# A change to a kernel

A Trainium2 kernel in raw Bass. Each change is traced through the code before it is run; then its result is given, and at the end why.

## The inputs

From the reference program:

~~~python
kernel_name = 'mk_conv_seq_d2_conv_nchw64_r4_22c021'
~~~

The reference program's inputs, by name, type and shape:

~~~text
x: float32 [8, 16, 64, 64]
L0_conv_ln_w: float32 [16]
L0_conv_ln_b: float32 [16]
L0_conv_dw_w: float32 [16, 1, 3, 3]
L0_conv_dw_b: float32 [16]
L0_conv_eca_w1: float32 [1, 1, 3]
L0_conv_eca_w2: float32 [1, 1, 3]
L0_conv_eca_w3: float32 [1, 1, 3]
L0_conv_eca_wc: float32 [1, 3, 3]
L0_conv_wq: float32 [16, 16]
L0_conv_wk: float32 [16, 16]
L0_conv_wv: float32 [16, 16]
L0_conv_down_w: float32 [8, 1, 2, 2]
L0_conv_down_b: float32 [8]
L0_conv_sa_w: float32 [1, 16]
L0_conv_sa_b: float32 [1]
L0_conv_po_w: float32 [16, 16]
L0_conv_po_b: float32 [16]
L1_conv_w_off: float32 [27, 16, 3, 3]
L1_conv_b_off: float32 [27]
L1_conv_w: float32 [16, 16, 3, 3]
L1_conv_b: float32 [16]
L1_conv_gamma: float32 [16]
L1_conv_beta: float32 [16]
~~~

## The kernel

This version passes the check below. Parts that the changes do not touch are left out, as marked.

~~~python
from contextlib import ExitStack
import numpy as np
import concourse.bass as bass
from concourse import mybir
F32 = mybir.dt.float32
BF16 = mybir.dt.bfloat16
ALU = mybir.AluOpType
ACT = mybir.ActivationFunctionType
AX = mybir.AxisListType
B, C, H, W = 8, 16, 64, 64
HW = H * W
P = B * C
WS = 8
NWR = H // WS
# ... lines 15 to 17 left out
HE = H + SHIFT
K1 = WS * WS
K2 = (WS // 2) ** 2
CH = 512
NCH = HW // CH
RPC = CH // W
KK = 9
OC = 3 * KK
PAIRS = B // 2
# ... lines 27 to 29 left out
NBLK = -(-H // NR)
# ... lines 31 to 34 left out
GR = 2
STEPS, SPC = H // 2, RPC // 2
THIRD = KK // 3 * NR
BASES = H + 2
SB, NB = 11, 6
SW = SB * NB
STARTS = (0, 6, 17, 28, 39, 43)
NG, GX = 3, 21
# ... lines 43 to 46 left out
XROWS = H + 2 * PADR + 1
WRING, MIRROR = 9, MS - 1
AHEAD = 6
ARING = 7
AIN = 5
NEG_V = 5
# ... lines 53 to 55 left out
GROUP = 16
XPARTS = ((0, 1), (1, 2), (2, 4), (4, NCH))
XS = (H + 2) * (W + 2)
_WCOLS = [("wq", C), ("wk", C), ("wv", C), ("po", C), ("sa", 1), ("woff", KK * OC), ("w", KK * C),
# ... lines 60 to 62 left out
_CCOLS = [("bmask", B), ("bmod", PAIRS), ("kxadd", 1), ("wide", 7 * B), ("ident", P), ("eps_bn", 1), ("h0", B), ("h1", B), ("ec", C), ("spread", 4 * P), ("eps_ln", 1), ("bmt", P), ("osum", P),
          ("lim", 1), ("plus", 1), ("low", 1), ("high", 1), ("half", 2), ("negh", 2), ("xrow", SW), ("selx", PAIRS * P)]
_GCOLS = [("negx", 1), ("gxg", CH), ("gpick", PAIRS * OC), ("jabs", NBLK * NR), ("yabs", H * KK)]
# ... lines 66 to 76 left out
def constants():
# ... lines 78 to 96 left out
    place = np.concatenate([32 * g + np.arange(OC) for g in range(PAIRS)])
    ch = np.full(P, -1)
    ch[place] = np.arange(PAIRS * OC) % OC
    isx = (ch >= KK) & (ch < 2 * KK)
    put("kxadd", (isx * (ch % 3 - 1.0))[:, None].astype(np.float32))
    s = np.arange(CH) % W
    put_general("gxg", isx[:, None] * s[None].astype(np.float32))
    put_general("gpick", (p[:, None] == place[None]).astype(np.float32))
    put("lim", np.where(isx, XLIM, np.where((ch >= 0) & (ch < KK), float(BR), 1e9))[:, None].astype(np.float32))
    isy = (ch >= 0) & (ch < KK)
    put("low", np.where(isy, -1.0, 1e30)[:, None].astype(np.float32))
    put("high", np.where(isy, 2.0, 1e30)[:, None].astype(np.float32))
    put("plus", (BR - p // GROUP % MS * 1.0)[:, None])
# ... lines 110 to 116 left out
    used = (lane < NG * GX) * 1.0
# ... lines 118 to 126 left out
    y, k = np.meshgrid(np.arange(H), np.arange(KK), indexing="ij")
# ... lines 128 to 131 left out
def build(nc, x, wpack, rpack, boff, consts, gconsts, out):
    ctx = ExitStack()
    with ctx:
# ... lines 135 to 138 left out
        px_dram = nc.dram_tensor("px_scratch", (B, H, KK, W), F32, kind="Internal").ap()
        offd = nc.dram_tensor("offset_rows", (2, H, OC, PAIRS, SW), F32, kind="Internal").ap()
        splitd = nc.dram_tensor("split_rows", (4, 2, P, H + 4, W), BF16, kind="Internal").ap()
        vertd = nc.dram_tensor("vertical_rows", (2 * MS, H + 4, KK, PAIRS, SW), F32, kind="Internal").ap()
        x0t = sb("x0", [P, HW])
# ... lines 144 to 151 left out
        two = sb("two", [P, 2, 2 * CH])
        rs = two[:, 0, CH:CH + P * 2].rearrange("p (h a) -> p h a", h=2)
        small = sb("small", [P, 64])
        neg = sb("neg", [P, 2, CH], BF16)
        ecab = sb("ecab", [B, 128])
        flag = sb("flag", [1, 1], mybir.dt.int32)
        def cutter(name, n):
            region, at = sb(name, [P, n]), [0]
            def cut(k):
                if k is None:
                    at[0] = 0
                    return None
                at[0] += k
                assert at[0] <= n, (name, at[0], n)
                return region[:, at[0] - k:at[0]]
            return cut
        cut = cutter("region", 28204)
        xe = cut(HE * HE)
        qw = cut(HW)
        kw = cut(HW)
        vw = cut(HW)
        kv = cut(NWR * NWR * 2 * K2)
        x1 = cut(HW)
        ye = cut(HE * HE)
        cut(None)
        xs_late = cut(PAIRS // 2 * XS)
        cut(None)
        osam = cut(H * PAIRS * C)
        sxf = cut(KK * 2 * CH // 2)
        cut(8)
        px = sxf.rearrange("p (r a) -> p r a", r=PXR)
        aw = cut(H * KK * NR)
        img = cut(IR * KK * C)
        mk = cut(H * PAIRS * KK)
        cut(None)
        ring = cut(ARING * BASE).rearrange("p (r a) -> p r a", r=ARING)
        wd = cut(NB * PAIRS * (WRING + MIRROR) * C).rearrange("p (b r c) -> p b r c", b=NB * PAIRS, c=C)
        vert, logit = cut(BASE), cut(BASE)
        xst = cut(2 * NB * W).rearrange("p (u b x) -> p u b x", u=2, b=NB)
        xr = cut(4 * KK * SW // 2).bitcast(BF16).rearrange("p (u k s) -> p u k s", u=4, k=KK)
        selx = cut(PAIRS * P // 2).bitcast(BF16).rearrange("p (i m) -> p i m", i=PAIRS)
        cut2 = cutter("region2", PAIRS // 2 * XS + NGC)
# ... lines 194 to 201 left out
        on = cut2(2 * P).rearrange("p (u k) -> p u k", u=2)
        sm = cut2(2 * 3 * 2 * B).rearrange("p (u t k) -> p u t k", u=2, t=3)
        cut2(None)
        xs_soon = cut2(PAIRS // 2 * XS)
# ... lines 206 to 210 left out
        cut2(None)
        cut2(PAIRS // 2 * XS)
        wq = cut2(KK * 32).rearrange("p (v e o) -> p v e o", v=KK, e=2)
        cut2(None)
        cut2(PAIRS // 2 * XS)
        gc = cut2(NGC)
        band_rows = uu[:, 2].rearrange("p o a -> p (o a)").rearrange("p (k a) -> p k a", k=KK)
        def xs_of(g):
            return (xs_soon, xs_late)[g // 2][:, g % 2 * XS:(g % 2 + 1) * XS]
# ... lines 220 to 228 stand in the diff
            return wr[:, WCOL[name][0]:WCOL[name][1]]
        def r_(name):
            return rp[:, RCOL[name][0]:RCOL[name][1]]
        def c_(name, parts=P):
            return cst[0:parts, CCOL[name][0]:CCOL[name][1]]
        def grid(flat, c):
            return flat.rearrange("p (r c) -> p r c", c=c)
        def g_(name, parts=P):
            return gc[0:parts, GCOL[name][0]:GCOL[name][1]]
        ident = c_("ident")
# ... lines 239 to 276 left out
        conv_ready, raw_out, hi_out, res_out, mid_out, lo_out, enc_out, low_ready = [
            sem(n) for n in ("conv_ready", "raw_out", "hi_out", "res_out", "mid_out", "lo_out", "enc_out", "low_ready")]
        part_stored = [sem("part_stored%d" % h) for h in range(2)]
        sel_ready, wq_ready, pad_stored, over_ready = sem("sel_ready"), sem("wq_ready"), sem("pad_stored"), sem("over_ready")
        comp_in, vabs_ready, vsig_ready, vhat_ready, vm_ready, vert_stored = [
            sem(n) for n in ("comp_in", "vabs_ready", "vsig_ready", "vhat_ready", "vm_ready", "vert_stored")]
        xr_in, a_in = [sem("xr_in%d" % u) for u in range(4)], [sem("a_in%d" % u) for u in range(AIN)]
        xst_ready, wd_ready, wd_out = sem("xst_ready"), sem("wd_ready"), sem("wd_out")
        pxr_ready, abs_out, hat_ready, nhat_ready = sem("pxr_ready"), sem("abs_out"), sem("hat_ready"), sem("nhat_ready")
        tap_ready, prod_ready, cv_ready, zr_ready = sem("tap_ready"), sem("prod_ready"), sem("cv_ready"), sem("zr_ready")
# ... lines 287 to 319 left out
                if finish is not None:
                    finish()
                eng.nop()
        block = ctx.enter_context(nc.Block())
        LAST = 2
        XO = (PADR - 1) * (W + 2)
        def store_px(eng, n, u, h):
            for g in range(PAIRS):
                row = 32 * g + KK
# ... lines 329 to 335 stand in the diff
        def _(sp):
            flat_x = x.rearrange("b c h w -> (b c) (h w)")
            for j, (c, d) in enumerate(XPARTS):
                if j == len(XPARTS) - 1:
                    sp.dma_start(cst[:, CFIRST:], consts[:, CFIRST:]).then_inc(k_in, 16)
                sp.dma_start(x0[:, c * CH:d * CH], flat_x[:, c * CH:d * CH]).then_inc(x_in[j], 16)
            sp.wait_ge(pads_ready, 7)
            for par in range(2):
                sp.dma_start(offd[par].rearrange("y k p s -> (y k p s)").rearrange("(p f) -> p f", p=P), xp[:, 0:H * OC * PSW // P]).then_inc(pad_stored, 16)
            for y in (0, H + 2):
                sp.dma_start(vertf[:, y * BASE:(y + 2) * BASE], xp[0:2 * MS, 0:2 * BASE]).then_inc(pad_stored, 16)
                sp.dma_start(splitd[:, :, :, y:y + 2, :].rearrange("c h p y s -> p (c h) (y s)"), neg.rearrange("p h (a s) -> p (h a) s", s=2 * W)).then_inc(pad_stored, 16)
            edges = [0] + [16 * j + 1 for j in range(1, 4)] + [H + 2]
# ... lines 349 to 354 left out
            def load_splits(b):
                for q in range(3):
                    rows = splitd.rearrange("c h p y s -> (c h) p y s").rearrange("a (g k) y s -> (a g) k y s", k=32)
                    k = KK + 3 * (2 - q)
                    sp.dma_start(xr[0:32, b % 4, 3 * q:3 * q + 3, 0:W], rows[:, k:k + 3, b + q, :]).then_inc(xr_in[b % 4], 16)
            def load_weights(b):
                for q in range(3):
                    at = (b + q + 1) * BASE - 3 * PSW * (q + 1)
                    sp.dma_start(ring[:, slot_of(b), 3 * PSW * q:3 * PSW * (q + 1)],
                                 vertf[:, at:at + 3 * PSW].unsqueeze(1).to_broadcast([2 * MS, C, 3 * PSW])).then_inc(a_in[b % AIN], 16)
            def load_compact(t):
                for to, k in ((vert, 0), (logit, 2 * KK)):
                    for par in range(2):
                        rows = offd[par, GROUP * t:GROUP * (t + 1), k:k + KK].rearrange("y k p s -> y (k p s)")
                        sp.dma_start(to[W * par:W * (par + 1), :], rows.unsqueeze(0).to_broadcast([MS, GROUP, BASE])).then_inc(comp_in, 16)
            def store_vertical(t):
                sp.wait_ge(vm_ready, t + 1)
                sp.dma_start(vertf[:, (2 + GROUP * t) * BASE:(2 + GROUP * (t + 1)) * BASE].rearrange("l (y f) -> l y f", y=GROUP), vert).then_inc(vert_stored, 16)
            def store_parts(n, h):
                sp.wait_ge(enc_out, 2 * n + h + 1)
                sp.wait_ge(lo_out, 2 * n + h + 1)
# ... lines 376 to 427 stand in the diff
                        sp.dma_start(xs_of(g)[32 * kx:32 * (kx + 1), 0:XS - kx], xp[32 * g:32 * (g + 1), XO + kx:XO + XS]).then_inc(gc_in, 16)
                sp.dma_start(gc, gconsts).then_inc(gc_in, 16)
                for n in range(NCH):
                    sp.wait_ge(om_out, done(n, 2))
                    store_px(sp, n, n % 2, 0)
                sp.wait_ge(om_ready, done(NCH - 1, 2))
                for u in range(2):
                    sp.wait_ge(px_stored[u], 16 * B * NCH // 2)
                for line in range(0, PXR, GR):
# ... lines 437 to 454 left out
        def _(pool):
# ... lines 456 to 461 left out
            pool.memset(neg[:, :, :], 0.0).then_inc(pads_ready, 1)
# ... lines 463 to 468 left out
            pool.tensor_copy(v1.rearrange("p u w (b c) -> p (u w) b c", b=B)[:, :, :, 0:1],
                             c_("bmask").unsqueeze(1).unsqueeze(3).to_broadcast([P, 4, B, 1])).then_inc(pads_ready, 1)
            pool.wait_ge(w_in, 32)
            for slot, name in ((WQ, "wq"), (WK, "wk"), (WV, "wv"), (PO, "po")):
                pool.tensor_tensor(bd[:, slot, :].rearrange("p (b c) -> p b c", b=B), mid(w_(name), B), end(c_("bmask"), C), ALU.mult).then_inc(wb_ready, 1)
            pool.tensor_tensor(bd[:, SA, :].rearrange("p (b c) -> p b c", b=B), end(c_("bmask"), C),
                               w_("sa").unsqueeze(1).to_broadcast([P, B, C]), ALU.mult).then_inc(wb_ready, 1)
# ... lines 476 to 480 left out
            pool.tensor_copy(xe3[:, H:HE, :], xe3[:, 0:SHIFT, :]).then_inc(ext_ready, 1)
# ... lines 482 to 484 left out
            pool.tensor_tensor(bcol[:, :], bcol[:, :], c_("kxadd"), ALU.add).then_inc(wb_ready, 1)
# ... lines 486 to 490 left out
            def four(i):
                for jj in range(4):
# ... lines 493 to 495 left out
                    pool.tensor_tensor(
                        kb[:, u].rearrange("p w (b k) -> p w b k", b=B),
                        kw[:, bass.ds(n * 2 * K1, 2 * K1)].rearrange("p (w k) -> p w k", w=2).unsqueeze(2).to_broadcast([P, 2, B, K1]),
                        mid(c_("h0"), 2).unsqueeze(3).to_broadcast([P, 2, B, K1]), ALU.mult).then_inc(staged, 1)
                    pool.wait_ge(down_step, 4 * NCH)
                    pool.tensor_tensor(
                        kvb[:, u].rearrange("p w t (b k) -> p (w t) b k", b=B),
                        kv[:, bass.ds(n * 4 * K2, 4 * K2)].rearrange("p (w k) -> p w k", w=4).unsqueeze(2).to_broadcast([P, 4, B, K2]),
                        mid(c_("h1"), 4).unsqueeze(3).to_broadcast([P, 4, B, K2]), ALU.mult).then_inc(staged, 1)
            with pool.Fori(0, NWR - 1) as i:
# ... lines 506 to 508 left out
                rows = x13[:, bass.ds(WS * i + WS, WS), 1:W]
                pool.tensor_tensor(rows, rows, tap1, ALU.add).then_inc(lead_ready, 1)
            four(NWR - 1)
            pool.wait_ge(ye_out, done(31))
            pool.tensor_copy(ye3[:, 0:SHIFT, SHIFT:HE], ye3[:, H:HE, SHIFT:HE]).then_inc(yext_ready, 1)
            pool.wait_ge(yext_ready, 1)
            pool.tensor_copy(ye3[:, 0:H, 0:SHIFT], ye3[:, 0:H, W:HE]).then_inc(yext_ready, 1)
            pool.sem_inc(gx_ready, 2)
            with pool.Fori(0, NCH // 2) as step:
                for u in range(2):
# ... lines 519 to 521 left out
                    pool.tensor_tensor(two[:, u, CH:], two[:, u, CH:], x1[:, bass.ds(n * CH, CH)], ALU.mult).then_inc(gx_ready, 1)
# ... lines 523 to 525 left out
            for u in range(4):
                pool.wait_ge(sel_ready, 4 + u)
                pool.tensor_copy(xr[32:34, u], mid(c_("xrow")[32:34], KK)).then_inc(sel_ready, 1)
            pool.wait_ge(sel_ready, 8)
            pool.tensor_copy(selx[0:34], c_("selx")[0:34].rearrange("p (i m) -> p i m", i=PAIRS)).then_inc(sel_ready, 1)
            pool.wait_ge(sel_ready, 9)
            for u in range(2):
                pool.memset(xst[:, u, :, NG * GX:W], 0.0).then_inc(sel_ready, 1)
            for q in range(KK):
                k = 3 * (2 - q // 3) + q % 3
                pool.tensor_tensor(wq[:, q], mid(w_("w")[:, C * k:C * (k + 1)], 2), end(c_("negh" if q < NEG_V else "half"), C), ALU.mult).then_inc(wq_ready, 1)
# ... lines 537 to 548 stand in the diff
                for blk in range(NB):
                    pool.tensor_copy(xst[:, row % 2, blk, 0:NG * GX].rearrange("p (g x) -> p g x", g=NG),
                                     xp3[:, row:row + 7:3, 1 + STARTS[blk]:1 + GX + STARTS[blk]]).then_inc(xst_ready, 1)
            def masked(t):
# ... lines 553 to 566 stand in the diff
                    two[:, u, :].rearrange("p (r h c) -> p r h c", h=2, c=W)[:, :, h, :],
                    xp3[:, bass.ds(RPC * yc + PADR, RPC), 1:1 + W],
                    c_("bmask")[:, bass.ds(g + h * PAIRS, 1)].unsqueeze(2).to_broadcast([P, RPC, W]),
                    ALU.mult).then_inc(is_ready, 1)
            def difference(g, yc, rows_of_band):
                rows = bass.ds(RPC * yc, RPC)
                pool.tensor_tensor(
                    aw4[:, rows],
                    py4[:, rows, bass.ds(g, 1), :].rearrange("p r g k -> p (r g) k").unsqueeze(3).to_broadcast([P, RPC, KK, NR]),
                    mid(rows_of_band, RPC).unsqueeze(2).to_broadcast([P, RPC, KK, NR]), ALU.subtract).then_inc(ad_ready, 1)
            def modulate(n, g, yc):
                rows = bass.ds(RPC * yc, RPC)
                pool.wait_ge(ar_ready, done(n))
                pool.sem_inc(pool_turn, 1)
                pool.tensor_tensor(
                    aw4[:, rows], aw4[:, rows],
                    mk4[:, rows, bass.ds(g, 1), :].rearrange("p r g k -> p (r g) k").unsqueeze(3).to_broadcast([P, RPC, KK, NR]),
                    ALU.mult).then_inc(aw_ready, 1)
            def folds():
                for b in range(BASES):
                    if b + AHEAD < BASES + MS - 1:
                        windows(b + AHEAD)
                    if b % GROUP == 10 and b // GROUP + 1 < H // GROUP:
                        masked(b // GROUP + 1)
            def general_start():
                pool.memset(img4[:, :, 0:TOP], 0.0).then_inc(zeros_ready, 1)
                pool.memset(img4[:, :, TOP + H:IR], 0.0).then_inc(zeros_ready, 1)
# ... lines 594 to 618 left out
        def _(dve):
# ... lines 620 to 625 left out
            v.tensor_scalar(bd[:, MEAN, :].rearrange("p (b c) -> p b c", b=B), end(c_("bmask"), C), 1.0 / C, None, ALU.mult).then_inc(mean_ready, 1)
            def deviations(n):
                rows = slice(n * RPC, (n + 1) * RPC)
                dve.wait_ge(mu_ready, n + 1)
                v.tensor_tensor(xe3[:, rows, 0:W], x03[:, rows, :], grid(PS[:, 0, :], W), ALU.subtract).then_inc(xc_ready, 1)
# ... lines 631 to 633 left out
            def normalise(n):
                rows = xe3[:, n * RPC:(n + 1) * RPC, 0:W].rearrange("p (c r) w -> p c r w", r=2)
                dve.wait_ge(rb_ready, n + 1)
                v.tensor_tensor(rows, rows, PS[:, 2:6, 0:P].rearrange("p c (r w) -> p c r w", r=2), ALU.mult).then_inc(xn_ready, 1)
            def halve(m):
                dve.wait_ge(v_out, done(2 * m + 1))
                dve.wait_ge(k_out, done(2 * m + 1))
                for tap in range(4):
                    for t, src in enumerate((kw, vw)):
                        o = kv4[:, 2 * NWR * m:2 * NWR * (m + 1), t, :].rearrange("p w (r s) -> p w r s", r=4)
                        s4 = src[:, 2 * m * CH:2 * (m + 1) * CH].rearrange("p (w r a s b) -> p a b w r s", r=4, a=2, s=4, b=2)[:, tap // 2, tap % 2]
                        if tap == 0:
                            ins = v.tensor_scalar(o, s4, w_("down")[:, 0:1], w_("down_b") if t == 0 else 0.0, ALU.mult, ALU.add)
                        else:
                            dve.wait_ge(down_step, 8 * m + 2 * tap - 1 + t)
                            ins = v.scalar_tensor_tensor(o, s4, w_("down")[:, tap:tap + 1], o, ALU.mult, ALU.add)
# ... lines 650 to 667 left out
            def scores(n, u):
# ... lines 669 to 675 left out
                v.tensor_tensor(ee[:, u, 0:B * K1].rearrange("p (b k) -> p b k", b=B), s0,
                                end(sm[:, u, 0, 0:B], K1), ALU.subtract).then_inc(sub_ready, 1)
                v.tensor_tensor(ee[:, u, B * K1:].rearrange("p (b k) -> p b k", b=B), s1,
                                end(sm[:, u, 0, B:2 * B], K2), ALU.subtract).then_inc(sub_ready, 1)
# ... lines 680 to 683 left out
            def normalise_heads(n, u):
                dve.wait_ge(rcp_ready, done(n))
                dve.wait_ge(ot_ready, free(n))
                for hd in range(2):
                    v.tensor_tensor(on[:, u, :].rearrange("p (b c) -> p b c", b=B)[:, :, CS * hd:CS * (hd + 1)],
                                    PS[:, 3, hd * P:(hd + 1) * P].rearrange("p (b c) -> p b c", b=B)[:, :, CS * hd:CS * (hd + 1)],
                                    end(sm[:, u, 2, B * hd:B * (hd + 1)], CS), ALU.mult).then_inc(on_ready, 1)
            taps = [(0, 0)] + [(dy, dx) for dy in (-1, 0, 1) for dx in (-1, 0, 1) if (dy, dx) != (0, 0)]
            def conv_taps(which, i):
                first, last = (isinstance(i, int) and i == e for e in (0, NWR - 1))
                before = 0 if first else (KK - 2) * i
                for t in which:
# ... lines 696 to 701 left out
                    if t == 0:
                        ins = v.tensor_scalar(dst, src, wcol, w_("dw_b"), ALU.mult, ALU.add)
                    else:
# ... lines 705 to 708 left out
                        ins = v.scalar_tensor_tensor(dst, src, wcol, dst, ALU.mult, ALU.add)
# ... lines 710 to 729 left out
            v.reduce_sum(small[:, 48 + NWR:49 + NWR], x1[:, (H - WS) * W:], axis=AX.X).then_inc(eca_step, 1)
# ... lines 731 to 734 left out
            v.tensor_scalar(small[:, 16:32], c_("ec"), small[:, 0:1], None, ALU.mult).then_inc(eca_step, 1)
            dve.wait_ge(eca_sum, 1)
            v.tensor_scalar(ecab[:, 4:20], PS[0:B, 6, 0:C], 1.0 / HW, None, ALU.mult).then_inc(eca_step, 1)
            dve.wait_ge(eca_step, 4)
            steps = 4
            for t in range(3):
                for j, d in enumerate((1, 2, 4)):
# ... lines 742 to 744 left out
                    if t == 0:
                        ins = v.tensor_scalar(zz, src, wc, None, ALU.mult)
                    else:
                        dve.wait_ge(eca_step, steps - 2)
                        ins = v.scalar_tensor_tensor(zz, src, wc, zz, ALU.mult, ALU.add)
                    ins.then_inc(eca_step, 1)
                    steps += 1
            for j in range(3):
                for t in range(3):
# ... lines 754 to 757 left out
                    if j == t == 0:
                        ins = v.tensor_scalar(acc, src, wc, None, ALU.mult)
                    else:
                        ins = v.scalar_tensor_tensor(acc, src, wc, acc, ALU.mult, ALU.add)
# ... lines 762 to 766 left out
            for kx in range(3):
                part, e = slice(32 * kx, 32 * (kx + 1)), 2 * (kx % 2)
                v.tensor_tensor(
                    woff[part].rearrange("p t (b k) -> p t b k", b=2)[:, :, :, 0:OC],
                    w_("woff")[part].rearrange("p (t x k) -> p t x k", t=3, k=OC)[:, :, kx, :].unsqueeze(2).to_broadcast([32, 3, 2, OC]),
                    mid(c_("bmod")[part, e:e + 2], 3).unsqueeze(3).to_broadcast([32, 3, 2, OC]), ALU.mult).then_inc(woff_ready, 1)
            dve.wait_ge(eca_back, 1)
            v.tensor_tensor(small[:, 32:48], PS[:, 6, 32:48], c_("ec"), ALU.mult).then_inc(eca_step, 1)
# ... lines 775 to 778 left out
            def attended(n, u):
                dve.wait_ge(y_used, free(n))
                v.tensor_scalar(grid(two[:, u, 0:CH], W), ye3[:, bass.ds(n * RPC, RPC), 0:W],
                                small[:, 1:2], w_("down_b"), ALU.mult, ALU.add).then_inc(yc_ready, 1)
            def residual(n):
                dve.wait_ge(po_ready, done(n))
                v.scalar_tensor_tensor(xp3[:, n * RPC + PADR:(n + 1) * RPC + PADR, 1:1 + W], grid(PS[:, 2 + n % 4, :], W), w_("po_b"),
                                       x03[:, n * RPC:(n + 1) * RPC, :], ALU.add, ALU.add).then_inc(xl_ready, 1)
            dve.wait_ge(pad_stored, 16 * 6)
            attended(0, 0)
            attended(1, 1)
            for n in range(NCH):
                if n + 2 < NCH:
                    attended(n + 2, n % 2)
                residual(n)
            def split(n, h):
                raw = two[:, n % 2, h * CH:(h + 1) * CH]
                dve.wait_ge(raw_out, 2 * n + h + 1)
# ... lines 797 to 807 stand in the diff
                v.tensor_scalar(rows, rows, 1.0, 1.0, ALU.min, ALU.subtract).then_inc(nhat_ready, 1)
            for n in range(NCH):
                for h in range(2):
                    split(n, h)
            dve.wait_ge(over_ready, 2 * NCH)
            v.reduce_max(small[:, 10:11], small[:, 16:16 + 2 * NCH], axis=AX.X).then_inc(over_ready, 1)
            dve.wait_ge(over_ready, 2 * NCH + 1)
            v.tensor_tensor(small[:, 12:13], small[:, 10:11], c_("lim"), ALU.subtract).then_inc(off_max, 1)
            dve.wait_ge(off_row, 1)
# ... lines 817 to 821 left out
            def products(n, line, u):
                for t in range(3):
                    dve.wait_ge(t_ready, 3 * n + t + 5)
                    v.tensor_tensor(
                        uu[:, 2 * u:2 * u + 2, :, THIRD * t:THIRD * (t + 1)], PS[:, 2 * t:2 * t + 2, 0:THIRD * C].rearrange("p h (a o) -> p h o a", o=C),
                        aw4[:, bass.ds(line, 2), 3 * t:3 * t + 3, :].rearrange("p h k j -> p h (k j)").unsqueeze(2).to_broadcast([P, 2, C, THIRD]),
                        ALU.mult).then_inc(u_ready, 1)
            def totals(line, g):
                return os4[:, bass.ds(line, 2), bass.ds(g, 1), :].rearrange("p y g o -> p y (g o)")
            def interpolate_bases():
                def product(b, k):
# ... lines 833 to 836 left out
                    v.tensor_tensor(part, taps, part, ALU.mult).then_inc(prod_ready, 1)
                def statistics(c):
                    dve.wait_ge(zr_ready, 4 * (c + 1))
                    v.bn_stats(bns[:, 6 * c:6 * (c + 1)], z[:, c * CH:(c + 1) * CH]).then_inc(stats_ready, 1)
                for b in range(BASES):
                    dve.wait_ge(a_in[b % AIN], 48 * (b // AIN + 1))
                    for k in range(3):
                        product(b, k)
                        if b + 1 < BASES:
# ... lines 846 to 849 left out
            def general_start():
                dve.wait_ge(gc_in, 16 * 7)
                for n in range(NCH):
# ... lines 853 to 856 left out
                    for h in range(2):
                        v.scalar_tensor_tensor(two[:, n % 2, h * CH:(h + 1) * CH], PS[:, 2 * h + n % 2, :],
                                               bcol[:, :], g_("gxg"), ALU.add, ALU.add).then_inc(om_out, 1)
# ... lines 860 to 862 left out
                v.tensor_tensor(py4, py4, g_("yabs").rearrange("p (r k) -> p r k", k=KK).unsqueeze(2).to_broadcast([P, H, PAIRS, KK]),
                                ALU.add).then_inc(abs_ready, 1)
            def interpolate(p, g, band):
                dve.wait_ge(aw_ready, p * NCH + NCH + LAST + 1)
                dve.sem_inc(dve_turn, 1)
                with dve.Fori(0, STEPS) as step:
# ... lines 869 to 873 left out
                    v.tensor_reduce(part, uu[:, 0:2], AX.X, ALU.add).then_inc(part_ready, 1)
                    dve.wait_ge(part_ready, n + 1)
                    v.tensor_tensor(totals(2 * step, g), totals(2 * step, g), part, ALU.add).then_inc(os_ready, 1)
            def general_end():
                dve.wait_ge(os_ready, done(NBLK * PAIRS * STEPS - 1))
                dve.sem_inc(ob_ready, 1)
                with dve.Fori(0, NCH) as n:
                    dve.wait_ge(z_ready, done(n))
                    dve.sem_inc(dve_turn, 1)
                    v.bn_stats(bns[:, bass.ds(6 * n, 6)], z[:, bass.ds(n * CH, CH)]).then_inc(stats_ready, 1)
# ... lines 884 to 887 left out
            v.tensor_scalar(small[:, 4:5], PS[:, 6, 0:1], -1.0 / B, None, ALU.mult).then_inc(bn_step, 1)
            dve.wait_ge(bn_step, 1)
            v.tensor_tensor(small[:, 5:6], small[:, 2:3], small[:, 4:5], ALU.add).then_inc(bn_step, 1)
            dve.wait_ge(bn_step, 2)
            v.scalar_tensor_tensor(small[:, 9:10], small[:, 5:6], small[:, 5:6], small[:, 3:4], ALU.mult, ALU.add).then_inc(bn_sq, 1)
# ... lines 893 to 895 left out
            v.tensor_tensor(small[:, 6:7], small[:, 6:7], w_("gamma"), ALU.mult).then_inc(bn_step, 1)
            dve.wait_ge(bn_step, 4)
            v.scalar_tensor_tensor(small[:, 7:8], small[:, 4:5], small[:, 6:7], w_("beta"), ALU.mult, ALU.add).then_inc(bn_aff, 1)
            with dve.Fori(0, 4) as n:
                dve.wait_ge(f_ready, n + 1)
                zc = z[:, bass.ds(n * 1024, 1024)]
                v.tensor_tensor(grid(zc, W), grid(zc, W), xp3[:, bass.ds(n * 16 + PADR, 16), 1:1 + W], ALU.add).then_inc(r_ready, 1)
        @block.scalar
        def _(act):
# ... lines 905 to 909 left out
            for g in range(PAIRS):
                act.dma_start(bcol[32 * g:32 * g + OC, :], boff[OC * g:OC * (g + 1), :]).then_inc(b_in, 16)
# ... lines 912 to 916 left out
            def squares(n):
                act.wait_ge(xc_ready, n + 1)
                act.wait_ge(var_ready, n - 1 if n >= 2 else 0)
                a.activation(grid(two[:, n % 2, 0:CH], W), xe3[:, n * RPC:(n + 1) * RPC, 0:W], ACT.Square).then_inc(sq_ready, 1)
            def deviation(h):
                act.wait_ge(var_ready, 4 * (h + 1))
                a.activation(rs[:, h], PS[:, 1, 0:P], ACT.Sqrt, bias=c_("eps_ln")).then_inc(std_ready, 1)
            def affine(n):
                rows = xe3[:, n * RPC:(n + 1) * RPC, 0:W]
                act.wait_ge(xn_ready, n + 1)
                a.activation(rows, rows, ACT.Identity, bias=w_("ln_b"), scale=w_("ln_w")).then_inc(ln_ready, 1)
            def by_rows(n):
                for j, (dst, s) in enumerate(((kw, k_out), (vw, v_out), (qw, q_out))):
                    act.wait_ge(qkv_ready, 3 * n + j + 1)
                    a.activation(dst[:, n * CH:(n + 1) * CH].rearrange("p (j r c) -> p r j c", j=NWR, r=WS),
                                 PS[:, 6 + (3 * n + j) % 2, :].rearrange("p (r j c) -> p r j c", j=NWR, r=WS), ACT.Copy).then_inc(s, 1)
# ... lines 933 to 949 left out
            def values(n, u):
                act.wait_ge(vt_ready, done(n))
                act.wait_ge(o_ready, free(n))
                for h in range(2):
                    a.activation(v0[64 * h:64 * (h + 1), u, :, :, h, 0:CS],
                                 PS[64 * h:64 * (h + 1), 4, 0:256].rearrange("p (w a b c) -> p w a b c", w=2, a=4, b=2)[:, :, :, h, 0:CS],
                                 ACT.Copy).then_inc(vt_out, 1)
                a.activation(v1[:, u].rearrange("p w (b c) -> p (w b) c", b=B)[:, :, CS:], PS[:, 4, 256:512].rearrange("p (b c) -> p b c", c=C)[:, :, CS:],
                             ACT.Copy).then_inc(vt_out, 1)
# ... lines 959 to 961 left out
            def probs(n, u):
                act.wait_ge(pt_ready, done(n))
                act.wait_ge(o_ready, free(n))
                a.activation(pts[:, u, 0:4, :].rearrange("p t k -> p (t k)"), PS[:, 6, :], ACT.Copy).then_inc(pt_out, 1)
                a.activation(pts[:, u, 4, :], PS[:, 7, 0:P], ACT.Copy).then_inc(pt_out, 1)
            def write(n, row, col):
                act.wait_ge(ot_ready, done(n))
                for_rows = ye3[:, bass.ds(row, WS), col:col + 2 * WS] if not isinstance(row, int) else ye3[:, row:row + WS, col:col + 2 * WS]
                a.activation(for_rows.rearrange("p r (w c) -> p w r c", w=2),
                             PS[:, 5, 0:P].rearrange("p (w r c) -> p w r c", w=2, r=WS), ACT.Copy).then_inc(ye_out, 1)
            act.wait_ge(pads_ready, 7)
            def stage(n, u):
                act.wait_ge(vt_ready, free(n))
                act.sem_inc(act_turn, 1)
                a.activation(qs[:, u], qw[:, bass.ds(n * 2 * K1, 2 * K1)].rearrange("p (w k) -> p w k", w=2), ACT.Copy).then_inc(q_staged, 1)
                a.activation(vs[:, u], vw[:, bass.ds(n * 2 * K1, 2 * K1)].rearrange("p (w k) -> p w k", w=2).unsqueeze(2).to_broadcast([P, 2, 2, K1]),
                             ACT.Copy).then_inc(q_staged, 1)
# ... lines 979 to 982 left out
            def lead(i):
# ... lines 984 to 988 left out
                a.activation(tap1, xe3[:, bass.ds(WS * i - 1, WS), 0:W - 1], ACT.Copy, scale=w_("dw")[:, 0:1]).then_inc(lead_step, 1)
            def row_sum(i):
                act.wait_ge(conv_step, (KK - 2) * (i + 1) + 2)
                act.sem_inc(act_turn, 1)
                rows = x1[:, bass.ds(i * CH, CH)]
                a.activation(rows, rows, ACT.Copy, accum_out=small[:, bass.ds(i + 49, 1)]).then_inc(x1_sum, 1)
# ... lines 995 to 1026 left out
            with act.Fori(0, NCH // 2) as step:
                i = step * 2
                for u in range(2):
# ... lines 1030 to 1032 left out
                    a.activation(two[:, u, CH:], PS[:, u, :], ACT.Sigmoid, bias=r_("sa_b")).then_inc(sg_ready, 1)
            def hats(n, i, loads):
                rows = px[:, GR * i:GR * (i + 1), :].rearrange("p q a -> p (q a)")
                act.wait_ge(px_in[i], 32 * loads)
                act.sem_inc(act_turn, 1)
                a.activation(rows, rows, ACT.Abs, bias=g_("negx")).then_inc(ab_ready, 1)
                act.wait_ge(t_ready, 3 * n + 1)
                act.wait_ge(ab_ready, done(n))
                a.activation(wt[:, i % 2].rearrange("p q k s -> p (q k s)"), rows, ACT.Relu, bias=1.0, scale=-1.0).then_inc(wt_ready, 1)
            def image_chunk(n, yc, u):
                act.wait_ge(im_ready, done(n))
                act.sem_inc(act_turn, 1)
                for b, k in enumerate((3, 3, 2)):
                    a.activation(img4[:, :, bass.ds(RPC * yc + TOP + 3 * b, k), :].rearrange("p k r o -> p r k o"),
                                 PS[:, 4 * u + b, 0:144 * k].rearrange("p (r k o) -> p r k o", k=KK, o=C),
                                 ACT.Copy).then_inc(im_out, 1)
            def hat(n, yc, stage):
                rows = aw4[:, bass.ds(RPC * yc, RPC)].rearrange("p r k j -> p (r k j)")
                act.wait_ge((ad_ready, aa_ready)[stage], done(n) + stage * NR)
                act.sem_inc(act_turn, 1)
                if stage == 0:
                    a.activation(rows, rows, ACT.Abs).then_inc(aa_ready, 1)
                else:
                    a.activation(rows, rows, ACT.Relu, bias=1.0, scale=-1.0).then_inc(ar_ready, 1)
            def weights(p, g, band):
# ... lines 1058 to 1062 left out
                a.activation(band_rows.rearrange("p k (r o) -> p k r o", o=C), img4[:, :, bass.ds(band * NR + TOP, NR), :], ACT.Copy).then_inc(band_ready, 1)
# ... lines 1064 to 1069 left out
            def general_start():
# ... lines 1071 to 1073 left out
                for n in range(NCH):
# ... lines 1075 to 1077 left out
                    for q in range(2):
                        rows, src = slice(n * RPC + 4 * q, n * RPC + 4 * q + 4), PS[:, 4 + q, 0:4 * PAIRS * OC].rearrange("p (r g k) -> p r g k", r=4, k=OC)
                        a.activation(py4[:, rows], src[:, :, :, 0:KK], ACT.Copy).then_inc(py_out, 1)
                        a.activation(mk4[:, rows], src[:, :, :, 2 * KK:3 * KK], ACT.Sigmoid).then_inc(mk_out, 1)
                act.wait_ge(zeros_ready, 2)
                act.wait_ge(py_out, done(NCH - 1, 2))
            def general_end():
                with act.Fori(0, NCH // 2) as step:
                    for u in range(2):
                        n = step * 2 + u
                        act.wait_ge(ot2_ready, done(n))
                        act.sem_inc(act_turn, 1)
                        a.activation(z[:, bass.ds(n * CH, CH)], PS[:, u, :], ACT.Identity, bias=w_("b")).then_inc(z_ready, 1)
            def raw_row(n, h):
                act.wait_ge(conv_ready, 2 * n + h + 1)
                raw = two[:, n % 2, h * CH:(h + 1) * CH]
                if n >= 2:
                    act.wait_ge(enc_out, 2 * n + h - 3)
# ... lines 1096 to 1107 stand in the diff
                a.activation(wd[:, :, row % WRING, :], src, ACT.Copy).then_inc(wd_out, 1)
                if row >= WRING and row % WRING < MIRROR:
                    a.activation(wd[:, :, WRING + row % WRING, :], src, ACT.Copy).then_inc(wd_out, 1)
            def distances(b, k):
                act.wait_ge(pxr_ready, 3 * b + k + 1)
                if b >= 2 and k == 0:
                    act.wait_ge(tap_ready, 3 * (b - 1))
                src = PS[:, 4:6, :].rearrange("p r (i a) -> p (r i) a", i=2)[:, :, 0:VS]
                a.activation(hb[:, b % 2, k].rearrange("p i v s -> p i (v s)"), src, ACT.Abs).then_inc(abs_out, 1)
            def hats_part(b, k):
                act.wait_ge(abs_out, 3 * b + k + 1)
                rows = hb[:, b % 2, k].rearrange("p i v s -> p i (v s)")[:, :, NEG_V * 2 * SB:]
                a.activation(rows, rows, ACT.Relu, bias=1.0, scale=-1.0).then_inc(hat_ready, 1)
            def vertical(t, part):
                act.wait_ge(comp_in, 64 * (t + 1))
                if part == 0:
                    a.activation(logit, logit, ACT.Sigmoid).then_inc(vsig_ready, 1)
                elif part == 1:
                    a.activation(vert, vert, ACT.Abs, bias=c_("plus")).then_inc(vabs_ready, 1)
                else:
                    act.wait_ge(vabs_ready, t + 1)
                    a.activation(vert, vert, ACT.Relu, bias=1.0, scale=-1.0).then_inc(vhat_ready, 1)
            for n in range(NCH):
                for h in range(2):
                    raw_row(n, h)
                for h in range(2):
# ... lines 1134 to 1140 stand in the diff
            for k in range(3):
                distances(0, k)
                hats_part(0, k)
            def hats_ahead():
                m = 0
                for b in range(BASES):
                    for k in range(3):
                        if b + 1 < BASES:
                            distances(b + 1, k)
                            hats_part(b + 1, k)
                        if k == 0 and b + AHEAD < BASES + MS - 1:
                            turned_row(b + AHEAD, 6)
# ... lines 1153 to 1155 left out
                    t, part = (b + 11) // GROUP, (b + 11) % GROUP
                    if 1 <= t < H // GROUP and part < 3:
                        vertical(t, part)
                conv_out(m)
            def conv_out(m):
                act.wait_ge(cv_ready, m + 1)
                if m == 0:
                    for h in range(2):
                        act.wait_ge(part_stored[h], 96 * NCH)
# ... lines 1165 to 1167 left out
            a.activation(small[:, 6:7], PS[:, 6, 1:2], ACT.Sqrt, bias=c_("eps_bn"), scale=1.0 / B).then_inc(bn_std, 1)
# ... lines 1169 to 1173 left out
        def _(pe):
# ... lines 1175 to 1180 left out
            def means(n):
# ... lines 1182 to 1186 left out
                mm(PS[:, 0, :], bd[:, MEAN, :], x0[:, n * CH:(n + 1) * CH]).then_inc(mu_ready, 1)
# ... lines 1188 to 1289 left out
            mm(PS[0:B, 6, 0:C], c_("bmask"), small[:, 16:32]).then_inc(eca_sum, 1)
# ... lines 1291 to 1294 left out
            def gate(n):
# ... lines 1296 to 1298 left out
                mm(PS[:, u, :], bd[:, SA, :], two[:, u, 0:CH]).then_inc(gate_ready, 1)
                if n >= 4:
                    pe.wait_ge(xl_ready, done(n - 4))
                mm(PS[:, 2 + n % 4, :], bd[:, PO, :], two[:, u, 0:CH], stop=False).then_inc(y_used, 1)
            gate(0)
            gate(1)
            for n in range(NCH):
                pe.wait_ge(gx_ready, done(n))
                mm(PS[:, 2 + n % 4, :], bd[:, PO, :], two[:, n % 2, CH:], start=False).then_inc(po_ready, 1)
# ... lines 1308 to 1329 left out
            def replicate(b, k):
# ... lines 1331 to 1335 left out
                ins.then_inc(pxr_ready, 1)
# ... lines 1337 to 1367 left out
            def taps_bases():
                def tap(b, k):
# ... lines 1370 to 1374 left out
                    for blk in (2 * k, 2 * k + 1):
                        for pair in range(2):
                            for r, e in ((0, 0), (1, 1), (0, 1), (1, 0)):
                                part, i, at = slice(W * r, W * r + NG * GX), 2 * pair + e, SB * (blk % 2)
# ... lines 1379 to 1382 left out
                def conv(m, part):
                    split = [ky for ky in range(3) if slot_of(2 * m + ky) == ARING - 1] or [1]
# ... lines 1385 to 1391 left out
                    for kx in range(3):
                        q = 3 * (2 - ky) + kx
                        for first, n, at in (((slot, 2, 0),) if slot + 2 <= ARING else ((slot, 1, 0), (0, 1, W))):
# ... lines 1395 to 1398 left out
                    if part == 2:
                        ins.then_inc(cv_ready, 1)
                pe.wait_ge(wq_ready, KK)
                for b in range(BASES):
                    pe.wait_ge(wd_out, turned_rows(max(AHEAD - 1, b + MS - 1)))
                    for k in range(3):
                        tap(b, k)
                        if b + 1 < BASES:
                            replicate(b + 1, k)
                        if k == 0 and b + AHEAD < BASES + MS - 1:
                            turned_row(b + AHEAD, 6, b + AHEAD - 1)
# ... lines 1410 to 1413 left out
                for part in range(3):
                    conv(H // 2 - 1, part)
            def general_start():
                pe.wait_ge(gc_in, 16 * 7)
                for n in range(NCH + 1):
# ... lines 1419 to 1422 left out
                    if n >= 1:
# ... lines 1424 to 1427 left out
                        for r in range(RPC):
                            for h in range(2):
                                q, line = r % 2, 2 * (r // 2) + h
                                ins = mm(PS[64 * q:64 * (q + 1), 4 + line // 4, (line % 4) * PAIRS * OC:(line % 4 + 1) * PAIRS * OC],
                                         two[:, m % 2, h * CH + r * W:h * CH + (r + 1) * W], g_("gpick"))
# ... lines 1433 to 1457 left out
            mm(PS[:, 6, 0:1], c_("osum"), small[:, 2:3]).then_inc(bn_mean, 1)
            pe.wait_ge(bn_sq, 1)
            mm(PS[:, 6, 1:2], c_("osum"), small[:, 9:10]).then_inc(bn_var, 1)
def kernel(**inputs):
# ... lines 1462 to 1475 left out
    rows = {"w1": a[L0 + "eca_w1"], "w2": a[L0 + "eca_w2"], "w3": a[L0 + "eca_w3"], "wc": a[L0 + "eca_wc"], "sa_b": a[L0 + "sa_b"]}
    consts, sel = constants()
    arrays = {
        "x": a["x"],
        "wpack": np.tile(np.concatenate([parts[n] for n, _ in _WCOLS], axis=1), (B, 1)),
        "rpack": np.concatenate([rows[n].reshape(1, -1) for n, _ in _RCOLS], axis=1),
# ... lines 1482 to 1490 left out
~~~

## The check

Each version is built for the chip and then run in the instruction-level simulator with its race detector on. The run must end, and the outputs must be finite and agree with the reference within bounds. A version can fail by a data race, a semaphore race, a deadlock, NaN or inf, wrong values, a read of memory that it has not written, or a refusal by the build. The simulator fills memory that was never written with NaN and refuses most reads of bytes that still belong to an earlier tile. The race detector takes semaphore waits and drains, with what follows from them, as order. Queue order serves between TensorE's matmuls and transposes, except in the row-tile case below; on another engine it does not order a compute instruction's write after an earlier compute instruction's read, whatever the distance. It also counts as data races, when nothing orders them, two engines on one PSUM bank and 32-partition quadrant, reads included; two matmuls from different row tiles of one tiling mode into one bank and quadrant; and two Pool instructions in which different Q7 cores both read or both write the same 16 partitions, the cores being counted from each operand's start partition. A wait on an engine's compute instruction covers its earlier compute instructions. Most reads of SBUF or PSUM bytes last written under another tensor's name are refused, padding included.

## Change 1, to the kernel above

~~~diff
--- before.py
+++ after.py
@@ -220,9 +220,13 @@
         py = x0t[:, 0:H * PAIRS * KK]
         x0 = x0t[:, :]
         z = x0t[:, :]
-        rr = x0t[:, 0:2 * CH].rearrange("p (h a) -> p h a", h=2)
-        offt = x0t[:, 2 * CH:4 * CH].rearrange("p (h a) -> p h a", h=2)
-        qt = x0t[:, 4 * CH:8 * CH].bitcast(BF16).rearrange("p (h c a) -> p h c a", h=2, c=4)
+        cut(None)
+        cut(PAIRS // 2 * XS)
+        early = cut(8 * CH)
+        scratch = [x0t[:, 0:8 * CH], early]
+        rr = [s[:, 0:2 * CH].rearrange("p (h a) -> p h a", h=2) for s in scratch]
+        offt = [s[:, 2 * CH:4 * CH].rearrange("p (h a) -> p h a", h=2) for s in scratch]
+        qt = [s[:, 4 * CH:8 * CH].bitcast(BF16).rearrange("p (h c a) -> p h c a", h=2, c=4) for s in scratch]
         bns = two[:, 0, CH + P:CH + P + 6 * NCH]
         PS = ctx.enter_context(nc.psum_tensor("PS", [P, 8, 512], F32))
         def w_(name):
@@ -329,7 +333,7 @@
                 eng.dma_start(px_dram[g + h * PAIRS, bass.ds(n * RPC, RPC)].rearrange("r k c -> k r c"),
                               two[row:row + KK, u, h * CH:(h + 1) * CH].rearrange("p (r c) -> p r c", c=W)).then_inc(px_stored[u], 16)
         def slot_of(b):
-            return (b + 4) % ARING
+            return (b + ARING - 1) % ARING
         def turned_rows(row):
             return row + 1 + max(0, row // WRING - 1) * MIRROR + (min(row % WRING + 1, MIRROR) if row >= WRING else 0)
         @block.sync
@@ -376,52 +380,52 @@
                 rows = slice(2 + RPC * n, 2 + RPC * (n + 1))
                 for g in range(PAIRS):
                     sp.dma_start(offd[g % 2, RPC * n:RPC * (n + 1), :, 2 * h + g // 2, 0:W].rearrange("y k s -> k y s"),
-                                 offt[32 * g:32 * g + OC, h].rearrange("p (y s) -> p y s", s=W)).then_inc(part_stored[h], 16)
-                sp.dma_start(splitd[0:3, h, :, rows, :].rearrange("c p y s -> p c (y s)"), qt[:, h, 0:3]).then_inc(part_stored[h], 16)
-                sp.dma_start(splitd[3, h, KK:P, rows, :].rearrange("p y s -> p (y s)"), qt[0:P - KK, h, 3]).then_inc(part_stored[h], 16)
+                                 offt[n % 2][32 * g:32 * g + OC, h].rearrange("p (y s) -> p y s", s=W)).then_inc(part_stored[n % 2], 16)
+                sp.dma_start(splitd[0:3, h, :, rows, :].rearrange("c p y s -> p c (y s)"), qt[n % 2][:, h, 0:3]).then_inc(part_stored[n % 2], 16)
+                sp.dma_start(splitd[3, h, KK:P, rows, :].rearrange("p y s -> p (y s)"), qt[n % 2][0:P - KK, h, 3]).then_inc(part_stored[n % 2], 16)
             sp.wait_ge(pad_stored, 16 * 6)
             for n in range(NCH):
                 for h in range(2):
                     store_parts(n, h)
                 if n == 2:
                     for h in range(2):
-                        sp.wait_ge(part_stored[h], 96 * 2)
+                        sp.wait_ge(part_stored[h], 192)
                     load_compact(0)
                     for b in range(4):
                         load_splits(b)
-                if n == 5:
+                if n == 6:
                     store_vertical(0)
-                if n == 6:
-                    sp.wait_ge(vert_stored, 16)
-                    for b in range(3):
-                        load_weights(b)
+            sp.wait_ge(vert_stored, 16)
+            load_weights(0)
             for h in range(2):
                 sp.wait_ge(part_stored[h], 96 * NCH)
             for b in range(4):
                 sp.wait_ge(xr_in[b], 48)
-            for b in range(3):
-                sp.wait_ge(a_in[b], 48)
+            sp.wait_ge(a_in[0], 48)
             def load_px(g, y, line):
                 for h in range(2):
                     sp.dma_start(px[W * h:W * (h + 1), line:line + GR, :].rearrange("p r a -> p (r a)"),
                                  px_dram[bass.ds(g + h * PAIRS, 1), bass.ds(y, GR)].rearrange("b r k c -> b (r k c)").to_broadcast([W, GR * KK * W])
                                  ).then_inc(px_in[line // GR], 16)
             def rows_ahead():
-                for b in range(3, BASES):
-                    t = (b + 12) // GROUP
-                    if b % GROUP == 4 and t < H // GROUP:
+                load_weights(1)
+                load_weights(2)
+                for b in range(BASES):
+                    t = (b + 14) // GROUP
+                    if b + 4 < BASES:
+                        sp.wait_ge(pxr_ready, 3 * (b + 1))
+                        load_splits(b + 4)
+                    if b % GROUP == 2 and t < H // GROUP:
                         sp.wait_ge(vert_stored, 16 * t)
                         load_compact(t)
-                    if b % GROUP == GROUP - 1 and (b + 1) // GROUP < H // GROUP:
-                        store_vertical((b + 1) // GROUP)
-                        sp.wait_ge(vert_stored, 16 * ((b + 1) // GROUP + 1))
-                    if b >= ARING:
-                        sp.wait_ge(cv_ready, (b - ARING) // 2 + 1)
-                    load_weights(b)
-                    if 4 <= b + 1 < BASES:
-                        sp.wait_ge(pxr_ready, 3 * (b - 2))
-                        if b + 1 >= 4:
-                            load_splits(b + 1)
+                    if b % GROUP == 12 and b // GROUP + 1 < H // GROUP:
+                        store_vertical(b // GROUP + 1)
+                    if b + 3 < BASES:
+                        if (b + 3) % GROUP == 0:
+                            sp.wait_ge(vert_stored, 16 * min((b + 3) // GROUP + 1, H // GROUP))
+                        if b + 3 >= ARING:
+                            sp.wait_ge(cv_ready, (b + 3 - ARING) // 2 + 1)
+                        load_weights(b + 3)
             def general_start():
                 for g in range(2):
                     for kx in range(3):
@@ -537,12 +541,12 @@
             def residual_part(n, h):
                 raw = two[:, n % 2, h * CH:(h + 1) * CH]
                 pool.wait_ge(hi_out, 2 * n + h + 1)
-                pool.tensor_tensor(rr[:, h], raw, qt[:, h, 0], ALU.subtract).then_inc(res_out, 1)
+                pool.tensor_tensor(rr[n % 2][:, h], raw, qt[n % 2][:, h, 0], ALU.subtract).then_inc(res_out, 1)
             def low_part(n, h):
                 pool.wait_ge(mid_out, 2 * n + h + 1)
-                if n >= 1:
-                    pool.wait_ge(part_stored[h], 96 * n)
-                pool.tensor_tensor(qt[:, h, 2], rr[:, h], qt[:, h, 1], ALU.subtract).then_inc(lo_out, 1)
+                if n >= 2:
+                    pool.wait_ge(part_stored[n % 2], 192 * (n // 2))
+                pool.tensor_tensor(qt[n % 2][:, h, 2], rr[n % 2][:, h], qt[n % 2][:, h, 1], ALU.subtract).then_inc(lo_out, 1)
             def windows(row):
                 if row >= 2:
                     pool.wait_ge(wd_ready, row - 1)
@@ -553,14 +557,16 @@
                 pool.wait_ge(vhat_ready, t + 1)
                 pool.wait_ge(vsig_ready, t + 1)
                 pool.tensor_tensor(vert, vert, logit, ALU.mult).then_inc(vm_ready, 1)
+            windows(0)
+            windows(1)
             for n in range(NCH):
+                if 3 <= n < AHEAD + 1:
+                    windows(n - 1)
                 for h in range(2):
                     residual_part(n, h)
                 for h in range(2):
                     low_part(n, h)
-                if n >= 2:
-                    windows(n - 2)
-                if n == 4:
+                if n == 5:
                     masked(0)
             def stage(g, yc, u, h):
                 pool.tensor_tensor(
@@ -797,11 +803,11 @@
                 v.tensor_scalar(neg[:, h], raw, c_("low"), None, ALU.is_ge).then_inc(low_ready, 1)
                 v.tensor_reduce(small[:, 16 + 2 * n + h:17 + 2 * n + h], raw, AX.X, ALU.max, apply_absolute_value=True).then_inc(over_ready, 1)
                 dve.wait_ge(low_ready, 4 * n + 2 * h + 1)
-                if n >= 1:
-                    dve.wait_ge(part_stored[h], 96 * n)
-                v.scalar_tensor_tensor(qt[:, h, 3], raw, c_("high"), neg[:, h], ALU.is_ge, ALU.add).then_inc(low_ready, 1)
+                if n >= 2:
+                    dve.wait_ge(part_stored[n % 2], 192 * (n // 2))
+                v.scalar_tensor_tensor(qt[n % 2][:, h, 3], raw, c_("high"), neg[:, h], ALU.is_ge, ALU.add).then_inc(low_ready, 1)
                 dve.wait_ge(low_ready, 4 * n + 2 * h + 2)
-                v.scalar_tensor_tensor(offt[:, h], qt[:, h, 3], -float(NG), raw, ALU.mult, ALU.add).then_inc(enc_out, 1)
+                v.scalar_tensor_tensor(offt[n % 2][:, h], qt[n % 2][:, h, 3], -float(NG), raw, ALU.mult, ALU.add).then_inc(enc_out, 1)
             def negative_hats(b, k):
                 dve.wait_ge(abs_out, 3 * b + k + 1)
                 rows = hb[:, b % 2, k, :, 0:NEG_V]
@@ -1096,12 +1102,12 @@
                     act.wait_ge(lo_out, 2 * n + h - 3)
                 a.activation(raw, PS[:, 2 * h + n % 2, :], ACT.Identity, bias=bcol[:, :]).then_inc(raw_out, 1)
                 act.wait_ge(raw_out, 2 * n + h + 1)
-                if n >= 1:
-                    act.wait_ge(part_stored[h], 96 * n)
-                a.activation(qt[:, h, 0], raw, ACT.Copy).then_inc(hi_out, 1)
+                if n >= 2:
+                    act.wait_ge(part_stored[n % 2], 192 * (n // 2))
+                a.activation(qt[n % 2][:, h, 0], raw, ACT.Copy).then_inc(hi_out, 1)
             def middle_part(n, h):
                 act.wait_ge(res_out, 2 * n + h + 1)
-                a.activation(qt[:, h, 1], rr[:, h], ACT.Copy).then_inc(mid_out, 1)
+                a.activation(qt[n % 2][:, h, 1], rr[n % 2][:, h], ACT.Copy).then_inc(mid_out, 1)
             def turned_row(row, bank):
                 act.wait_ge(wd_ready, row + 1)
                 src = PS[:, bank, 0:NB * PAIRS * C].rearrange("p (b c) -> p b c", c=C)
@@ -1134,7 +1140,7 @@
                     middle_part(n, h)
                 if n >= 2:
                     turned_row(n - 2, 6 + n % 2)
-                if n == 4:
+                if n == 5:
                     for part in range(3):
                         vertical(0, part)
             act.wait_ge(conv_ready, 2 * NCH)
~~~

### Trace

1. Hunks in order.
 - Scratch: `cut(None)`, `cut(PAIRS // 2 * XS)`, `early = cut(8 * CH)`. `rr`, `offt` and `qt` become two-entry lists, x0t for even n and `early` for odd n.
 - `slot_of` goes from (b+4)%7 to (b+6)%7.
 - SP: `part_stored` is indexed by n%2; `store_vertical(0)` moves to n==6; only `load_weights(0)` precedes the branch; `rows_ahead` is rewritten.
 - Pool: residual and low parts take n%2; windows(0) and windows(1) go before the loop, the rest at n=3..6; `masked(0)` moves to n==5.
 - DVE `split` and Act `raw_row` / `middle_part` take n%2 and 192*(n//2); Act's vertical(0) moves to n==5.

2. Where does `early` lie? XS = 66*66 = 4356, so it covers columns 8712..12808. BASE = 9*4*66 = 2376. The ring is 7*2376 = 16632, wd 4608 (MS=4), vert and logit 4752, xst 768, xr 1188, selx 256. These sum to 28204, exactly the region's size, so the figures hold. `early` overlaps ring slots 3 (7128..9504), 4 and 5 (to 14256). It misses slot 6 (14256..16632), xs_late (0..8712), wd, vert and xst.

3. Are earlier owners of those columns finished? With HE=68, which SHIFT=4 gives, kw is 8720..12816 and qw ends at 8720. Pool's kb copies, DVE's `halve` and Act's staging read them in the attention phase. Their results reach ye through `ye_out`, then attended, gate, residual and the offset conv. The first odd write, Act's hi part of n=1, follows `conv_ready`. It is ordered. The tensor name is still `region`, and the bf16 bitcast of a slice is the form xr uses.

4. part_stored counts. One chunk issues (4+1+1)*16 = 96 per h, so 192 on its parity. Chunk 2 waits 192 (chunk 0), chunk 3 waits 192 (chunk 1), chunk 4 waits 384, chunk 7 waits 576. The final value is 4*192 = 768 = `96 * NCH`, so the closing waits of SP and Act are right.

5. Can different increments meet a wait? Stores of (2,0) raise part_stored[0] while DVE or Pool may be at its h=1 wait for 192. Those stores need `enc_out` 5 and `lo_out` 5, which follow the h=0 waits of DVE, Pool and Act for 192. Chunk 0 has therefore fully landed, and each engine's h=1 wait repeats a value it has already seen. SP's wait at n==2 is satisfied the same way: chunk 2 could not have been issued earlier. Chunk 4 behaves alike at 384. No partial sum of two chunks can be mistaken.

6. Scratch reuse within a parity. `rr[n%2][:, h]` is rewritten at n after Act read it at n-2; Pool waited on `mid_out` for that read. qt part 0 is read by Pool at n-2 before `lo_out`, which the stores await, and Act waits for the stores. Parts 1, 2, 3 and offt have their own part_stored wait or one earlier on the same engine. `two` keeps its `enc_out` and `lo_out` waits.

7. Do windows(0) and windows(1) read xp too early? With PADR=5 (rows up to 68+6 = 74, XROWS 75) they read rows 0,3,6 and 1,4,7. Rows 6 and 7 come from residual(0). No wait on `xl_ready` is printed in `windows`. Pool has already passed the loop over gx_ready, whose last trip needs the sigmoid of gate(7). The wait line there is left out, but the product needs it. PE executes gate(6), with its wait `xl_ready, done(n - 4)` = done(2), before gate(7)'s matmul. Residuals 0..2 are therefore ordered before windows(0). Rows 8..11, read by windows(2)..(5), also belong to residual(0).

8. xst overlaps ye. attended(7) feeds gate(7), hence the same chain covers ye's readers. windows(0) and (1) use different halves. windows(2) at n=3 waits `wd_ready` 1, windows(5) at n=6 waits 4. PE's turned rows 0..3 need only windows from earlier Pool trips if PE keeps row n-2 at trip n, as Act does; PE's lines are left out. That makes no cycle, and rows 0..5 are still supplied.

9. masked(0). SP at n=2 loads compact rows 0..15, which are chunks 0 and 1. Act runs vertical(0) at the end of n=5, Pool masks at the end of n=5, and SP stores after issuing chunk 6. Neither Act nor Pool needs chunk 6 before that. No cycle forms.

10. Ring start. Base 0 goes to slot 6, clear of `early`, after vert_stored 16. Bases 1, 2, 3 go to slots 0, 1, 2 only after part_stored 768, when the offset conv and all scratch users are done. Base 4 in slot 3 is covered by the same wait. On the general path only base 0 was preloaded, and its a_in wait remains.

11. `slot_of` wrap. For m=0 the slots are 6,0,1, so ky=0 wraps into (6) and (0), which the printed two-piece tuple handles. Previously m=1 had ky=0 at slot 6. The unseen operands in `product` are not guessed at.

12. `rows_ahead`, b=0: wait pxr 3, splits 4, weights 3. b=4: weights 7 reuses slot 6 after cv_ready 1; base 0 is last read by conv(0). b=6: weights 9 waits cv 2, and base 2 is last read by conv(1). b=62: weights 65 waits cv 30, since base 58 ends with conv(29). Splits b+4 follow the replication of b into the same xr quarter.

13. Vertical tiles: tile t fills rows 2+16t..17+16t, so base 16 is the first to need tile 1. At b=12 tile 1 is stored, and at b=13 the wait is 32. Bases 32, 48 and 64 wait 48, 64 and 64 (rows 66 and 67 are padding). Compact t=1 loads at b=2 after vert_stored 16; Act uses it at b=5..7, Pool at b=10, SP stores at b=12. Tile 3 loads at b=34 and is stored at b=44.

14. Deadlock or sharing on a_in? At b, SP waits for replicate(b), in PE trip b-1, with weights through b+2 already issued. conv((b-4)//2) needs bases up to b-1. Base 5 shares a_in[0], already waited by SP. Base 6 is issued after replicate(3), hence after tap(2,2); base 8 after replicate(5). The old order's `pxr_ready` wait before base 8 was replicate(4)'s, and `cv_ready` 1 stands before base 8 in both orders. The tap bank wait is left out.

15. Weighing: no printed line yields a fault. The riskiest new access is windows(0) reading xp row 6 before the loop, closed by gate's `xl_ready, done(n - 4)` through gate(7)'s sigmoid. Next is the parity semaphore, closed by the `192 * (n // 2)` waits before each store. The forecast is a pass, with residual risk in omitted PE and DVE lines.

Verdict before the run: it passes the check (chance of passing: 81 in 100).

### Result

The version passed the check. It also gave the right result on a Trainium2 chip.

## Why change 1 passed

A near version failed with a semaphore race:

~~~text
SemaphoreRace: Activation (I-4450) waits for semaphore $174 part_stored0 >= 96, which can be met by SP (I-119) (incremented it to 16), SP (I-120) (incremented it to 32), SP (I-121) (incremented it to 48), SP (I-122) (incremented it to 64), SP (I-123) (incremented it to 80), SP (I-124) (incremented it to 96) and also by SP (I-120) (incremented it to 32), SP (I-121) (incremented it to 48), SP (I-122) (incremented it to 64), SP (I-123) (incremented it to 80), SP (I-124) (incremented it to 96), SP (I-135) (incremented it to 112): on hardware the wait may pass after either.
~~~

From that version to this one (the hunks that bear on the fault; one other is left out):

~~~diff
--- before.py
+++ after.py
@@ -381,7 +381,7 @@
                 for g in range(PAIRS):
                     sp.dma_start(offd[g % 2, RPC * n:RPC * (n + 1), :, 2 * h + g // 2, 0:W].rearrange("y k s -> k y s"),
-                                 offt[n % 2][32 * g:32 * g + OC, h].rearrange("p (y s) -> p y s", s=W)).then_inc(part_stored[h], 16)
-                sp.dma_start(splitd[0:3, h, :, rows, :].rearrange("c p y s -> p c (y s)"), qt[n % 2][:, h, 0:3]).then_inc(part_stored[h], 16)
-                sp.dma_start(splitd[3, h, KK:P, rows, :].rearrange("p y s -> p (y s)"), qt[n % 2][0:P - KK, h, 3]).then_inc(part_stored[h], 16)
+                                 offt[n % 2][32 * g:32 * g + OC, h].rearrange("p (y s) -> p y s", s=W)).then_inc(part_stored[n % 2], 16)
+                sp.dma_start(splitd[0:3, h, :, rows, :].rearrange("c p y s -> p c (y s)"), qt[n % 2][:, h, 0:3]).then_inc(part_stored[n % 2], 16)
+                sp.dma_start(splitd[3, h, KK:P, rows, :].rearrange("p y s -> p (y s)"), qt[n % 2][0:P - KK, h, 3]).then_inc(part_stored[n % 2], 16)
             sp.wait_ge(pad_stored, 16 * 6)
             for n in range(NCH):
@@ -546,5 +546,5 @@
                 pool.wait_ge(mid_out, 2 * n + h + 1)
                 if n >= 2:
-                    pool.wait_ge(part_stored[h], 96 * (n - 1))
+                    pool.wait_ge(part_stored[n % 2], 192 * (n // 2))
                 pool.tensor_tensor(qt[n % 2][:, h, 2], rr[n % 2][:, h], qt[n % 2][:, h, 1], ALU.subtract).then_inc(lo_out, 1)
             def windows(row):
@@ -805,5 +805,5 @@
                 dve.wait_ge(low_ready, 4 * n + 2 * h + 1)
                 if n >= 2:
-                    dve.wait_ge(part_stored[h], 96 * (n - 1))
+                    dve.wait_ge(part_stored[n % 2], 192 * (n // 2))
                 v.scalar_tensor_tensor(qt[n % 2][:, h, 3], raw, c_("high"), neg[:, h], ALU.is_ge, ALU.add).then_inc(low_ready, 1)
                 dve.wait_ge(low_ready, 4 * n + 2 * h + 2)
@@ -1104,5 +1104,5 @@
                 act.wait_ge(raw_out, 2 * n + h + 1)
                 if n >= 2:
-                    act.wait_ge(part_stored[h], 96 * (n - 1))
+                    act.wait_ge(part_stored[n % 2], 192 * (n // 2))
                 a.activation(qt[n % 2][:, h, 0], raw, ACT.Copy).then_inc(hi_out, 1)
             def middle_part(n, h):
~~~

The riskiest point is completion counting once two chunks may be in flight. In the near version chunks n and n+1 used different scratch but both incremented `part_stored[h]`, and reuse waited for `96 * (n - 1)`. The first such wait is n = 2, h = 0, for 96. The message shows SP I-119 to I-124 reaching 96, or I-120 to I-124 plus I-135 doing so. I-135 is likely the first store of chunk 1, because 6 stores of 16 fill chunk 0's share. The wait could therefore pass while I-119 still read the scratch. The skill's DMA page states this rule: two DMAs in flight sharing one semaphore can satisfy a wait early, so each in-flight slot needs its own.

Here the increments go to `part_stored[n % 2]` and reuse waits for `192 * (n // 2)`. Chunk 1 cannot fill chunk 0's count. Chunk 2's stores need `enc_out` and `lo_out`, which follow the waits of DVE, Pool and Activation for 192, so chunk 0 has landed before semaphore 0 rises again. Before the change a single scratch and `96 * n` at n >= 1 kept chunks apart on each `part_stored[h]`.

The early `windows(0)` and `windows(1)` read rows of `residual(0)`, which gate(6)'s wait on `xl_ready` orders, provided the omitted lines carry the sigmoid into Pool's product.

The trace in hindsight. The forecast was right. Step 5 decided it: stores of (2,0) need `enc_out` 5 and `lo_out` 5, which come after the first wait for 192 on DVE, Pool and Activation; SP's own wait at n == 2 comes later, when chunk 0 has already landed. Step 4's counts recompute: 6 * 16 = 96 per h, 192 per chunk, 768 at the end. Step 2's 28204 and the span 8712..12808 also recompute, as do the ring, tile and `cv_ready` numbers of steps 10, 12 and 13. Steps 7, 8, 11 and 14 leaned on omitted lines: Pool's product wait, PE's turned rows, the operands of `product`, and the tap bank wait. The pass settles those doubts for the simulator. The chip run gave the right result, which alone does not prove each order.

To carry over. When a single DMA scratch becomes two alternating slots, check that each slot has its own completion semaphore, or that the other slot's increments are ordered after the wait or after the increments it counts, and that a slot's next stores are issued only after a wait on its previous full count has passed, so that later waits for the same count only repeat a value already reached.
